# A change to a kernel

A Trainium2 kernel in raw Bass. Each change is traced through the code before it is run; then its result is given, and at the end why.

## The inputs

From the reference program:

~~~python
kernel_name = 'mk_adj_resnorm_d2_adj_r2_614c04'
~~~

The reference program's inputs, by name, type and shape:

~~~text
x: float32 [8, 1024, 128]
adj: float32 [1024, 1024]
L0_gnn_Theta1: float32 [640, 128]
L0_gnn_bias: float32 [128]
L1_gnn_W: float32 [128, 128]
L1_gnn_a_src: float32 [128, 1]
L1_gnn_a_dst: float32 [128, 1]
~~~

## The kernel

This version passes the check below.

~~~python
from contextlib import ExitStack
import concourse.bass as bass
from concourse import mybir
F32, F32R, BF16, U8 = mybir.dt.float32, mybir.dt.float32r, mybir.dt.bfloat16, mybir.dt.uint8
ALU = mybir.AluOpType
ACT = mybir.ActivationFunctionType
P = 128
B, N, F = 8, 1024, 128
K = N // P
PAIR = 2
GROUPS = B // PAIR
SLOTS = 2 * K
STEPS = PAIR * K
RING = 8
HB, MB = 2, 3
FIRST = HB + 3
BANK = 512
HW = F + 3
PVW = F + 1
PV_PER_BANK = BANK // PVW
PV_BANKS = -(-K // PV_PER_BANK)
ALPHA, EPS, MASKED = 0.2, 1e-5, -1e30
XT_TILE, D_TILE = 0, (2, 7)
MAXES = {0: (0, (0,)), 1: (0, (1, 2, 3)), 2: (0, (4, 5, 6, 7)),
         8: (1, (0, 1)), 9: (1, (2, 3)), 10: (1, (4, 5)), 11: (1, (6, 7))}
STEPS_IN = {5: (0,), 6: (1,), 8: (2,), 9: (3,), 10: (4, 5), 11: (6,), 12: (7,), 13: (8,), 14: (9,)}
PV_IN = {8: (0,), 9: (1,), 10: (2,), 11: (3, 4), 12: (5,), 13: (6, 7)}
OLD_PV_IN = {0: (11,), 1: (12, 13), 2: (14,), 3: (15,)}
POOL_BLOCKS = (1, 3, 5)
MADE, MULTIPLIED = 10, 8
SUMS_SLOT = 14
H1_SLOT = 4
OLD_SUMS_SLOT, OLD_OUT_SLOT = 4, 6
def on_pool(s):
    return s % K in POOL_BLOCKS
def nth(s):
    return sum(on_pool(e) == on_pool(s) for e in range(s))
class Signal:
    def __init__(self, sem, per, first, unit=1):
        self.sem, self.per, self.first, self.unit = sem, per, first, unit
    def level(self, t, i):
        return (t - self.first) * (self.per * self.unit) + (i + 1) * self.unit
def wait(eng, signal, t, i, up=None):
    level = signal.level(t, i)
    if up is not None:
        if not isinstance(level, int):
            register = eng.alloc_register()
            eng.reg_mov(register, level)
            level = register
        eng.wait_ge(up, 1)
    eng.wait_ge(signal.sem, level)
    if up is not None and not isinstance(level, int):
        eng.free_register(level)
def chebyshev_then_attention(nc, x, xt, adj, adjt, theta, bias, w, wt, a_src, a_dst, ident_in, out):
    with ExitStack() as ctx:
        def sb(name, shape, dt=F32):
            return ctx.enter_context(nc.sbuf_tensor(name, shape, dt))
        def sem(name):
            return ctx.enter_context(nc.semaphore(name))
        a_hi = sb("a_hi", [P, K, N], F32R)
        a_lo = sb("a_lo", [P, K, N], F32R)
        neg = sb("neg", [P, K, N], BF16)
        mask_t = sb("mask_t", [P, K - len(POOL_BLOCKS), N], U8)
        neg_t = sb("neg_t", [P, len(POOL_BLOCKS), N], BF16)
        y_hi = sb("y_hi", [P, K, PAIR * F], F32R)
        y_lo = sb("y_lo", [P, K, PAIR * F], F32R)
        z_hi = sb("z_hi", [P, K, PAIR * F], F32R)
        z_lo = sb("z_lo", [P, K, PAIR * F], F32R)
        xt_sb = sb("xt_sb", [P, K, PAIR, P])
        xn = sb("xn", [P, PAIR, K, F])
        xres = sb("xres", [P, PAIR, K, F])
        haug = sb("haug", [P, PAIR, K, HW])
        rows_ab = sb("rows_ab", [P, PAIR, 2, N])
        ring = sb("ring", [P, RING, N])
        ident = sb("ident", [P, P])
        t24 = sb("t24", [P, F])
        t13 = sb("t13", [P, F])
        t0 = sb("t0", [P, F])
        w_aug = sb("w_aug", [P, F + 2])
        ones = sb("ones", [P, P], F32R)
        bias_r = sb("bias_r", [P, F], F32R)
        minus_half = sb("minus_half", [P, K])
        stats1 = sb("stats1", [P, PAIR, 6])
        mv1 = sb("mv1", [P, K, PAIR, 2])
        rstd1 = sb("rstd1", [P, K, PAIR])
        nmr1 = sb("nmr1", [P, K, PAIR])
        stats2 = sb("stats2", [P, K, 6])
        mv2 = sb("mv2", [P, PAIR, K, 2])
        rstd2 = sb("rstd2", [P, PAIR, K])
        nmr2 = sb("nmr2", [P, PAIR, K])
        d_col = sb("d_col", [P, PAIR, K])
        d02 = sb("d02", [P, PAIR, K])
        dmax = sb("dmax", [P, K])
        ab_col = sb("ab_col", [P, PAIR, 2, K])
        rsum = sb("rsum", [P, PAIR, K])
        hop_ps = ctx.enter_context(nc.psum_tensor("hop_ps", [P, HB, BANK], F32))
        misc_ps = ctx.enter_context(nc.psum_tensor("misc_ps", [P, MB, BANK], F32))
        pv_ps = ctx.enter_context(nc.psum_tensor("pv_ps", [P, PV_BANKS, BANK], F32))
        d_row = nc.dram_tensor("d_row", [PAIR, P, K], F32, kind="Internal").ap()
        ab_row = nc.dram_tensor("ab_row", [PAIR, 2, P, K], F32, kind="Internal").ap()
        consts_in, theta_in = sem("consts_in"), sem("theta_in")
        a_in = [sem(f"a_in{k}") for k in range(K)]
        at_in = [sem(f"at_in{k}") for k in range(K)]
        a_hi_done, a_lo_done, neg_done, mask_done = sem("a_hi_done"), sem("a_lo_done"), sem("neg_done"), sem("mask_done")
        theta_done, wa_mm, w_done, half_done, bias_done, dve_setup = (
            sem("theta_done"), sem("wa_mm"), sem("w_done"), sem("half_done"), sem("bias_done"), sem("dve_setup"))
        xt_in = [Signal(sem(f"xt_in{c}"), 1, 0, 16) for c in range(K)]
        x_in = Signal(sem("x_in"), 1, 0, 16)
        y_mm, y_hi_done, y_lo_done = (Signal(sem(s), K, 0) for s in ("y_mm", "y_hi_done", "y_lo_done"))
        hop_mm = Signal(sem("hop_mm"), SLOTS, 0)
        z_hi_done, z_lo_done = (Signal(sem(s), K, 0) for s in ("z_hi_done", "z_lo_done"))
        x1_done, bn1_done, mv1_done, eps1_done, rstd1_done, nmr1_done, xn_done = (
            Signal(sem(s), K, 0) for s in ("x1_done", "bn1_done", "mv1_done", "eps1_done", "rstd1_done", "nmr1_done", "xn_done"))
        tr_mm, xt_ev, h_mm, h_ev = (Signal(sem(s), K, 0) for s in ("tr_mm", "xt_ev", "h_mm", "h_ev"))
        xres_in = [Signal(sem(f"xres_in{b}"), 1, 0, 16) for b in range(PAIR)]
        d_ready, ab_ready = (Signal(sem(s), PAIR, 0) for s in ("d_ready", "ab_ready"))
        d_out, ab_out = (Signal(sem(s), PAIR, 0, 16) for s in ("d_out", "ab_out"))
        d_in = [Signal(sem(f"d_in{b}"), 1, 0, 16) for b in range(PAIR)]
        a_row_in = [Signal(sem(f"a_row_in{b}"), 1, 0, 16) for b in range(PAIR)]
        b_row_in = [Signal(sem(f"b_row_in{b}"), 1, 0, 16) for b in range(PAIR)]
        max_done, logit_done, m_done = Signal(sem("max_done"), STEPS, 0), Signal(sem("logit_done"), PAIR, 0), Signal(sem("m_done"), PAIR, 0)
        t2_done, z_done, pv_mm = (
            Signal(sem(s), STEPS, 0) for s in ("t2_done", "z_done", "pv_mm"))
        on_dve = STEPS - PAIR * len(POOL_BLOCKS)
        exp_done = (Signal(sem("exp_done"), on_dve, 0), Signal(sem("masked_exp_done"), STEPS - on_dve, 0))
        zm_done, p_done = Signal(sem("zm_done"), STEPS - on_dve, 0), Signal(sem("p_done"), on_dve, 0)
        rsum_done, elu_done, w_sum, y_done, bn2_done, mv2_done, eps2_done, rstd2_done, nmr2_done, out_done = (
            Signal(sem(s), PAIR, 0) for s in
            ("rsum_done", "elu_done", "w_sum", "y_done", "bn2_done", "mv2_done", "eps2_done", "rstd2_done", "nmr2_done", "out_done"))
        out_stored = [Signal(sem(f"out_stored{b}"), 1, 0, 16) for b in range(PAIR)]
        def passes(eng, one_pass):
            one_pass(0, True, False, False)
            one_pass(1, True, True, False)
            with eng.Fori(2, GROUPS) as t:
                one_pass(t, True, True, True)
            one_pass(GROUPS, False, True, True)
            one_pass(GROUPS + 1, False, False, True)
        def misc_free(eng, t, pos, layer0):
            prev = pos - MB
            if prev >= 2 * K:
                wait(eng, h_ev, t - 1, prev - 2 * K)
            elif prev >= K:
                wait(eng, xt_ev, t - 1, prev - K)
            elif prev >= 0 and layer0:
                wait(eng, y_lo_done, t, prev)
        def hop_bank(t, slot):
            if isinstance(t, int) and t == 0 and HB <= slot < FIRST:
                return pv_ps[:, slot - HB, 0:PAIR * F]
            return hop_ps[:, slot % HB, 0:PAIR * F]
        block = ctx.enter_context(nc.Block())
        @block.sync
        def _(sp):
            for c in range(1, K, 2):
                sp.dma_start(xt_sb[:, c], xt[0][:, c]).then_inc(xt_in[c].sem, 16)
            for k in range(K):
                sp.dma_start(ring[:, k, :], adj[:, k, :]).then_inc(a_in[k], 16)
            for dst, src in ((ident[:], ident_in), (w_aug[:, 0:F], w)):
                sp.dma_start(dst, src).then_inc(consts_in, 16)
            sp.dma_start(xres[:, 1, 0, :], wt).then_inc(consts_in, 16)
            sp.dma_start(xres[:, 1, 1, 0:1], a_src).then_inc(consts_in, 16)
            sp.dma_start(xres[:, 1, 1, 1:2], a_dst).then_inc(consts_in, 16)
            sp.dma_start(xres[0:1, 1, 2, :], bias).then_inc(consts_in, 16)
            sp.dma_start(xres[1:2, 1, 2, :], bias).then_inc(consts_in, 16)
            sp.dma_start(xn[:], x[0]).then_inc(x_in.sem, 16)
            for k in range(K):
                sp.wait_ge(a_hi_done, k + 1)
                sp.wait_ge(a_lo_done, k + 1)
                sp.wait_ge(neg_done, k + 1)
                sp.dma_start(ring[:, k, :], adjt[:, k, :]).then_inc(at_in[k], 16)
            def d_to_dram(u, b):
                wait(sp, d_ready, u, b)
                sp.dma_start(d_row[b], d_col[:, b, :]).then_inc(d_out.sem, 16)
            def d_to_all(u, b):
                wait(sp, d_out, u, b)
                sp.dma_start(ring[:, D_TILE[b], :],
                             d_row[b].rearrange("(o p) k -> o (p k)", o=1).broadcast_to([P, N])).then_inc(d_in[b].sem, 16)
            def ab_to_dram(u, b):
                wait(sp, ab_ready, u, b)
                sp.dma_start(ab_row[b].rearrange("a p k -> p a k"), ab_col[:, b]).then_inc(ab_out.sem, 16)
            def ab_to_all(u, b, old):
                if old:
                    wait(sp, out_stored[b], u - 1, 0, theta_done)
                wait(sp, ab_out, u, b)
                for a, signal in ((1, b_row_in), (0, a_row_in)):
                    sp.dma_start(rows_ab[:, b, a], ab_row[b, a].rearrange("(o p) k -> o (p k)", o=1).broadcast_to([P, N])
                                 ).then_inc(signal[b].sem, 16)
            def x_to_residual(u, b, old):
                if old:
                    wait(sp, y_done, u - 1, b, theta_done)
                wait(sp, xn_done, u, K - 1)
                sp.dma_start(xres[:, b], xn[:, b]).then_inc(xres_in[b].sem, 16)
            def one_pass(t, layer0, new, old):
                if not new:
                    return
                u = t - 1
                d_to_dram(u, 0)
                d_to_all(u, 0)
                x_to_residual(u, 0, old)
                ab_to_dram(u, 0)
                ab_to_all(u, 0, old)
                d_to_dram(u, 1)
                d_to_all(u, 1)
                x_to_residual(u, 1, old)
                if layer0:
                    for b in range(PAIR):
                        wait(sp, xres_in[b], u, 0, theta_done)
                    wait(sp, tr_mm, u, K - 1)
                    sp.dma_start(xn[:], x[t]).then_inc(x_in.sem, 16)
                ab_to_dram(u, 1)
                ab_to_all(u, 1, old)
            passes(sp, one_pass)
            for b in range(PAIR):
                wait(sp, out_stored[b], GROUPS - 1, 0)
        @block.gpsimd
        def _(pool):
            nc.gpsimd.memset(minus_half[:], -0.5).then_inc(half_done, 1)
            pool.wait_ge(half_done, 1)
            def rstd1_of(t, c):
                wait(pool, mv1_done, t, c, half_done)
                nc.gpsimd.tensor_scalar(rstd1[:, c, :], mv1[:, c, :, 1], EPS, 1.0, ALU.add, ALU.mult)
                nc.gpsimd.tensor_scalar(nmr1[:, c, :], mv1[:, c, :, 0], -1.0, 0.0, ALU.mult, ALU.add).then_inc(eps1_done.sem, 1)
                wait(pool, eps1_done, t, c)
                nc.gpsimd.tensor_tensor(rstd1[:, c, :], rstd1[:, c, :], minus_half[:, 0:PAIR], ALU.pow).then_inc(rstd1_done.sem, 1)
                wait(pool, rstd1_done, t, c)
                nc.gpsimd.tensor_tensor(nmr1[:, c, :], nmr1[:, c, :], rstd1[:, c, :], ALU.mult).then_inc(nmr1_done.sem, 1)
            def norm2_of(t, b):
                wait(pool, mv2_done, t, b, half_done)
                nc.gpsimd.tensor_scalar(rstd2[:, b], mv2[:, b, :, 1], EPS, 1.0, ALU.add, ALU.mult)
                nc.gpsimd.tensor_scalar(nmr2[:, b], mv2[:, b, :, 0], -1.0, 0.0, ALU.mult, ALU.add).then_inc(eps2_done.sem, 1)
                wait(pool, eps2_done, t, b)
                nc.gpsimd.tensor_tensor(rstd2[:, b], rstd2[:, b], minus_half[:, 0:K], ALU.pow).then_inc(rstd2_done.sem, 1)
                wait(pool, rstd2_done, t, b)
                nc.gpsimd.tensor_tensor(nmr2[:, b], nmr2[:, b], rstd2[:, b], ALU.mult).then_inc(nmr2_done.sem, 1)
            def store(t, b):
                wait(pool, out_done, t, b, half_done)
                pool.dma_start(out[t][:, b], rows_ab[:, b, 0, :].rearrange("p (k f) -> p k f", k=K)).then_inc(out_stored[b].sem, 16)
            def mask_z(t, s):
                if on_pool(s):
                    wait(pool, z_done, t, s)
                    nc.gpsimd.tensor_tensor(ring[:, s % RING, :], ring[:, s % RING, :], neg_t[:, nth(s % K), :],
                                            ALU.add).then_inc(zm_done.sem, 1)
            def one_pass(t, layer0, new, old):
                u, o = t - 1, t - 2
                if old:
                    mask_z(o, 11)
                    mask_z(o, 13)
                    norm2_of(o, 0)
                    store(o, 0)
                for slot in range(SLOTS):
                    if old and slot == OLD_OUT_SLOT + 2:
                        norm2_of(o, 1)
                    if new:
                        for s in STEPS_IN.get(slot, ()):
                            mask_z(u, s)
                    if old and slot == OLD_OUT_SLOT + 3:
                        store(o, 1)
                    if layer0 and slot >= K:
                        rstd1_of(t, slot - K)
            passes(pool, one_pass)
        @block.scalar
        def _(act):
            act.dma_start(xres[:, 0, 0:5, :], theta).then_inc(theta_in, 16)
            for c in range(0, K, 2):
                act.dma_start(xt_sb[:, c], xt[0][:, c]).then_inc(xt_in[c].sem, 16)
            def split_a_hi(k):
                act.wait_ge(a_in[k], 16)
                nc.scalar.copy(a_hi[:, k, :], ring[:, k, :]).then_inc(a_hi_done, 1)
            def copy_y_hi(t, c):
                wait(act, y_mm, t, c)
                if not (isinstance(t, int) and t == 0):
                    wait(act, hop_mm, t - 1, K - 1)
                nc.scalar.copy(y_hi[:, c, :], misc_ps[:, c % MB, 0:PAIR * F]).then_inc(y_hi_done.sem, 1)
            def copy_z_hi(t, c):
                wait(act, hop_mm, t, c)
                if not (isinstance(t, int) and t == 0):
                    wait(act, hop_mm, t - 1, SLOTS - 1)
                nc.scalar.copy(z_hi[:, c, :], hop_bank(t, c)).then_inc(z_hi_done.sem, 1)
            def normalise0(t, c):
                wait(act, nmr1_done, t, c)
                for b in range(PAIR):
                    last = nc.scalar.activation(xn[:, b, c, :], xn[:, b, c, :], ACT.Identity,
                                                bias=nmr1[:, c, b:b + 1], scale=rstd1[:, c, b:b + 1])
                last.then_inc(xn_done.sem, 1)
            def next_xt(t, c):
                wait(act, hop_mm, t, K + c)
                act.dma_start(xt_sb[:, c], xt[(t + 1) % GROUPS][:, c]).then_inc(xt_in[c].sem, 16)
            def second_branch(t, s, old=True):
                b, k = divmod(s, K)
                if k == 0:
                    wait(act, b_row_in[b], t, 0)
                if s == XT_TILE + 1:
                    wait(act, h_mm, t, K - 1)
                elif s == D_TILE[1]:
                    wait(act, max_done, t, STEPS - 1)
                elif s >= RING:
                    wait(act, pv_mm, t, s - RING)
                elif s >= MULTIPLIED - RING and old:
                    wait(act, pv_mm, t - 1, s + STEPS - RING)
                nc.scalar.activation(ring[:, s % RING, :].rearrange("p (k q) -> p k q", k=K),
                                     rows_ab[:, b, 1].rearrange("p (q k) -> p k q", k=K),
                                     ACT.Identity, bias=d02[:, b, k:k + 1], scale=1.0).then_inc(t2_done.sem, 1)
            def exp(t, s):
                if on_pool(s):
                    wait(act, zm_done, t, nth(s))
                else:
                    wait(act, z_done, t, s)
                nc.scalar.activation(ring[:, s % RING, :], ring[:, s % RING, :], ACT.Exp).then_inc(exp_done[on_pool(s)].sem, 1)
            def elu_parts(t, b):
                wait(act, rsum_done, t, b)
                flat = rows_ab[:, b]
                for i in range(K):
                    src = pv_ps[:, i // PV_PER_BANK, (i % PV_PER_BANK) * PVW + 1:(i % PV_PER_BANK + 1) * PVW]
                    nc.scalar.activation(flat[:, 0, i * F:(i + 1) * F], src, ACT.Relu, scale=rsum[:, b, i:i + 1])
                    last = nc.scalar.activation(flat[:, 1, i * F:(i + 1) * F], src, ACT.Exp, scale=rsum[:, b, i:i + 1])
                last.then_inc(elu_done.sem, 1)
            def copy_xt(u, c):
                wait(act, tr_mm, u, c)
                nc.scalar.copy(ring[:, XT_TILE:XT_TILE + PAIR, c * P:(c + 1) * P],
                               misc_ps[:, (K + c) % MB, 0:PAIR * P].rearrange("p (b q) -> p b q", b=PAIR)).then_inc(xt_ev.sem, 1)
            def copy_h(u, i):
                b, half = divmod(i, K // 2)
                wait(act, h_mm, u, i)
                nc.scalar.copy(haug[:, b, 2 * half:2 * half + 2, 1:HW],
                               misc_ps[:, (2 * K + i) % MB, :].rearrange("p (e n) -> p e n", e=2)[:, :, 0:F + 2]
                               ).then_inc(h_ev.sem, 1)
            def make(u, slot, old):
                for s in STEPS_IN.get(slot, ()):
                    if s == 0:
                        second_branch(u, 0, old)
                    if s + 1 < K:
                        second_branch(u, s + 1, old)
                    if not on_pool(s):
                        exp(u, s)
                    if s + 1 >= K:
                        second_branch(u, s + 1, old)
            def normalise1(t, b):
                wait(act, nmr2_done, t, b)
                for k in range(K):
                    y = rows_ab[:, b, 0, k * F:(k + 1) * F]
                    last = nc.scalar.activation(y, y, ACT.Identity, bias=nmr2[:, b, k:k + 1], scale=rstd2[:, b, k:k + 1])
                last.then_inc(out_done.sem, 1)
            def one_pass(t, layer0, new, old):
                u, o = t - 1, t - 2
                if new and not layer0:
                    normalise0(u, K - 1)
                if layer0:
                    for c in range(K):
                        copy_y_hi(t, c)
                        if new and c == MB - 1:
                            normalise0(u, K - 1)
                        if old and c == K // 2:
                            second_branch(o, 11)
                    if not new:
                        for k in range(K):
                            split_a_hi(k)
                elif old:
                    second_branch(o, 11)
                if old:
                    exp(o, 10)
                    second_branch(o, 12)
                if new:
                    for c in range(K):
                        copy_xt(u, c)
                if old:
                    second_branch(o, 13)
                    exp(o, 11)
                    exp(o, 12)
                if new:
                    for i in range(K // 2):
                        copy_h(u, i)
                if old:
                    second_branch(o, 14)
                for slot in range(SLOTS):
                    if new and slot == H1_SLOT:
                        for i in range(K // 2, K):
                            copy_h(u, i)
                    if layer0 and slot < K:
                        copy_z_hi(t, slot)
                    if slot == K and not new and layer0:
                        act.wait_ge(wa_mm, 1)
                        nc.scalar.copy(w_aug[:, F:F + 2], pv_ps[:, 0, 0:2]).then_inc(w_done, 1)
                    if new:
                        for s in STEPS_IN.get(slot - 1, ()):
                            if on_pool(s):
                                exp(u, s)
                    if old:
                        if slot == 0:
                            second_branch(o, 15)
                            exp(o, 13)
                            exp(o, 14)
                        if slot == 1:
                            normalise1(o, 0)
                            exp(o, 15)
                        if slot == OLD_SUMS_SLOT:
                            elu_parts(o, 1)
                        if slot == OLD_OUT_SLOT + 2:
                            normalise1(o, 1)
                    if new:
                        if slot == SUMS_SLOT:
                            elu_parts(u, 0)
                        make(u, slot, old)
                    if layer0 and slot > K:
                        normalise0(t, slot - K - 1)
                        next_xt(t, slot - K - 1)
                if layer0:
                    next_xt(t, K - 1)
            passes(act, one_pass)
            for c in range(K):
                wait(act, xt_in[c], GROUPS, 0)
        @block.tensor
        def _(pe):
            def w_a():
                pe.wait_ge(consts_in, 16 * 7)
                nc.tensor.matmul(pv_ps[:, 0, 0:2], xres[:, 1, 0, :], xres[:, 1, 1, 0:2], start=True, stop=True).then_inc(wa_mm, 1)
            pe.wait_ge(theta_done, 3)
            def transpose_x(t, c, layer0):
                wait(pe, xn_done, t - 1, c)
                misc_free(pe, t, K + c, layer0)
                for b in range(PAIR):
                    mm = nc.tensor.transpose(misc_ps[:, (K + c) % MB, b * P:(b + 1) * P], xn[:, b, c, :], ident[:])
                mm.then_inc(tr_mm.sem, 1)
            def project_h(t, i):
                b, half = divmod(i, K // 2)
                wait(pe, xt_ev, t - 1, 2 * half + 1)
                misc_free(pe, t, 2 * K + i, True)
                for e in range(2):
                    k = 2 * half + e
                    mm = nc.tensor.matmul(misc_ps[:, (2 * K + i) % MB, e * 256:e * 256 + F + 2],
                                          ring[:, XT_TILE + b, k * P:(k + 1) * P], w_aug[:], start=True, stop=True)
                mm.then_inc(h_mm.sem, 1)
            def project_y(t, c):
                wait(pe, xt_in[c], t, 0)
                misc_free(pe, t, c, True)
                for b in range(PAIR):
                    mm = nc.tensor.matmul(misc_ps[:, c % MB, b * F:(b + 1) * F], xt_sb[:, c, b, :], t24[:],
                                          start=True, stop=True)
                mm.then_inc(y_mm.sem, 1)
            def hop(t, first, together):
                second = first >= K
                hi, lo = (z_hi, z_lo) if second else (y_hi, y_lo)
                th = t0 if second else t13
                prev = first - HB
                if isinstance(t, int) and t == 0 and FIRST <= first < FIRST + HB:
                    prev = HB - 1
                if prev >= K:
                    wait(pe, x1_done, t, prev - K)
                elif prev >= 0:
                    wait(pe, z_lo_done, t, prev)
                elif not (isinstance(t, int) and t == 0):
                    wait(pe, x1_done, t - 1, prev + K)
                for k in range(K):
                    if first % K == 0:
                        wait(pe, z_lo_done if second else y_lo_done, t, k)
                    if isinstance(t, int) and first == 0:
                        pe.wait_ge(a_hi_done, k + 1)
                        pe.wait_ge(a_lo_done, k + 1)
                    for slot in range(first, first + together):
                        c = slot % K
                        dst = hop_bank(t, slot)
                        for n, (sta, mov) in enumerate(((a_hi, hi), (a_hi, lo), (a_lo, hi))):
                            last = k == K - 1 and n == 2
                            if last:
                                for b in range(PAIR):
                                    nc.tensor.matmul(dst[:, b * F:(b + 1) * F], xt_sb[:, c, b, :], th[:],
                                                     start=False, stop=False)
                                if second:
                                    nc.tensor.matmul(dst.rearrange("p (b f) -> p b f", b=PAIR), ones[:],
                                                     bias_r[:].unsqueeze(1).broadcast_to([P, PAIR, F]), start=False, stop=False)
                            mm = nc.tensor.matmul(dst, sta[:, k, c * P:(c + 1) * P], mov[:, k, :],
                                                  start=(k == 0 and n == 0), stop=last)
                        if k == K - 1:
                            mm.then_inc(hop_mm.sem, 1)
            def pv(t, s, old=True):
                b, k = divmod(s, K)
                wait(pe, exp_done[1] if on_pool(s) else p_done, t, nth(s))
                if s == K:
                    wait(pe, elu_done, t, 0)
                if s == 0 and old:
                    wait(pe, elu_done, t - 1, 1)
                for i in range(K):
                    bank, at = divmod(i, PV_PER_BANK)
                    mm = nc.tensor.matmul(pv_ps[:, bank, at * PVW:(at + 1) * PVW],
                                          ring[:, s % RING, i * P:(i + 1) * P], haug[:, b, k, 0:PVW],
                                          start=(k == 0 and at == 0), stop=(k == K - 1), skip_group_check=True)
                mm.then_inc(pv_mm.sem, 1)
            def one_pass(t, layer0, new, old):
                u, o = t - 1, t - 2
                if layer0:
                    for c in range(K):
                        project_y(t, c)
                if old:
                    pv(o, 8)
                    pv(o, 9)
                if new:
                    pe.wait_ge(w_done, 1)
                    for c in range(K):
                        transpose_x(t, c, layer0)
                if old:
                    pv(o, 10)
                if new:
                    for i in range(K // 2):
                        project_h(t, i)
                for slot in range(SLOTS):
                    if new and slot == H1_SLOT:
                        for i in range(K // 2, K):
                            project_h(t, i)
                    if layer0 and not new and slot == 0:
                        hop(t, 0, FIRST)
                    elif layer0 and (new or slot >= FIRST):
                        hop(t, slot, 1)
                    if layer0 and not new and slot == K:
                        w_a()
                    if old:
                        for s in OLD_PV_IN.get(slot, ()):
                            pv(o, s)
                    if new:
                        for s in PV_IN.get(slot, ()):
                            pv(u, s, old)
            passes(pe, one_pass)
        @block.vector
        def _(dve):
            v = nc.vector
            chain = [0]
            def link(ins):
                chain[0] += 1
                ins.then_inc(dve_setup, 1)
                dve.wait_ge(dve_setup, chain[0])
            dve.wait_ge(theta_in, 16)
            th = xres[:, 0]
            link(v.tensor_tensor(t24[:], th[:, 2, :], th[:, 4, :], ALU.add))
            v.tensor_tensor(t0[:], th[:, 0, :], t24[:], ALU.subtract).then_inc(theta_done, 1)
            v.tensor_tensor(t13[:], th[:, 1, :], th[:, 3, :], ALU.add).then_inc(theta_done, 1)
            dve.wait_ge(theta_done, 2)
            v.tensor_scalar(t24[:], t24[:], 2.0, None, ALU.mult).then_inc(theta_done, 1)
            def constants():
                dve.wait_ge(consts_in, 16 * 7)
                link(v.memset(haug[:, :, :, 0:1], 1.0))
                link(v.memset(xres[:, 1, 3, :], 1.0))
                link(v.tensor_copy(ones[:], xres[:, 1, 3, :]))
                link(v.memset(xres[:, 1, 4, :], 0.0))
                link(v.tensor_copy(bias_r[:, 0:F], xres[:, 1, 4, :]))
                two = slice(0, 2)
                link(v.tensor_copy(bias_r[two, 0:F], xres[two, 1, 2, :]))
                link(v.tensor_tensor(xres[two, 1, 3, :], xres[two, 1, 2, :], bias_r[two, 0:F].bitcast(F32), ALU.subtract))
                link(v.tensor_scalar(xres[two, 1, 4, :], bias_r[two, 0:F].bitcast(F32), ident[two, 0:1], None, ALU.mult))
                link(v.scalar_tensor_tensor(bias_r[two, 0:F], xres[two, 1, 3, :], ident[two, 1:2],
                                            xres[two, 1, 4, :], ALU.mult, ALU.add))
            def split_a_lo(k):
                dve.wait_ge(a_hi_done, k + 1)
                v.tensor_tensor(a_lo[:, k, :], ring[:, k, :], a_hi[:, k, :].bitcast(F32), ALU.subtract).then_inc(a_lo_done, 1)
            def neg_of(k):
                dve.wait_ge(a_lo_done, k + 1)
                link(v.tensor_scalar(neg[:, k, :], ring[:, k, :], 0.0, MASKED, ALU.is_le, ALU.mult))
                diag = ring[:, k, k * P:(k + 1) * P]
                link(v.tensor_tensor(diag, diag, ident[:], ALU.add))
                v.tensor_scalar(neg[:, k, k * P:(k + 1) * P], diag, 0.0, MASKED, ALU.is_le, ALU.mult).then_inc(neg_done, 1)
            def mask_of(k):
                to, ops = (neg_t, (MASKED, ALU.is_le, ALU.mult)) if on_pool(k) else (mask_t, (None, ALU.is_gt))
                dve.wait_ge(at_in[k], 16)
                link(v.tensor_scalar(to[:, nth(k), :], ring[:, k, :], 0.0, *ops))
                diag = ring[:, k, k * P:(k + 1) * P]
                link(v.tensor_tensor(diag, diag, ident[:], ALU.add))
                v.tensor_scalar(to[:, nth(k), k * P:(k + 1) * P], diag, 0.0, *ops).then_inc(mask_done, 1)
            def sub_y_lo(t, c):
                wait(dve, y_hi_done, t, c)
                v.tensor_tensor(y_lo[:, c, :], misc_ps[:, c % MB, 0:PAIR * F], y_hi[:, c, :].bitcast(F32),
                                ALU.subtract).then_inc(y_lo_done.sem, 1)
            def sub_z_lo(t, c):
                wait(dve, z_hi_done, t, c)
                v.tensor_tensor(z_lo[:, c, :], hop_bank(t, c), z_hi[:, c, :].bitcast(F32),
                                ALU.subtract).then_inc(z_lo_done.sem, 1)
            def residual0(t, c):
                if c == 0:
                    wait(dve, x_in, t, 0)
                wait(dve, hop_mm, t, K + c)
                v.scalar_tensor_tensor(xn[:, :, c, :], hop_ps[:, c % HB, 0:PAIR * F].rearrange("p (b f) -> p b f", b=PAIR),
                                       0.0, xn[:, :, c, :], ALU.max, ALU.add).then_inc(x1_done.sem, 1)
                wait(dve, x1_done, t, c)
                for b in range(PAIR):
                    last = v.bn_stats(stats1[:, b, :], xn[:, b, c, :])
                last.then_inc(bn1_done.sem, 1)
                wait(dve, bn1_done, t, c, theta_done)
                for b in range(PAIR):
                    last = v.bn_aggr(mv1[:, c, b, :], stats1[:, b, :])
                last.then_inc(mv1_done.sem, 1)
            def d_columns(t, b):
                wait(dve, h_ev, t, (b + 1) * K // 2 - 1)
                v.tensor_copy(d_col[:, b, :], haug[:, b, :, F + 2])
                v.tensor_scalar(d02[:, b, :], haug[:, b, :, F + 2], ALPHA, None, ALU.mult).then_inc(d_ready.sem, 1)
            def masked_max(t, b, k):
                if k == 0:
                    wait(dve, d_in[b], t, 0, theta_done)
                v.tensor_tensor_reduce(rows_ab[:, b, 1, :].rearrange("p (k q) -> p k q", k=K),
                                       neg[:, k, :].rearrange("p (k q) -> p k q", k=K),
                                       ring[:, D_TILE[b], :].rearrange("p (q k) -> p k q", k=K),
                                       1.0, 4 * MASKED, ALU.add, ALU.max, dmax[:, k:k + 1]).then_inc(max_done.sem, 1)
                wait(dve, max_done, t, b * K + k, theta_done)
            def ab_columns(t, b):
                s = haug[:, b, :, F + 1]
                v.tensor_tensor(dmax[:], s, dmax[:], ALU.add).then_inc(logit_done.sem, 1)
                wait(dve, logit_done, t, b)
                v.scalar_tensor_tensor(dmax[:], dmax[:], ALPHA, dmax[:], ALU.mult, ALU.max).then_inc(m_done.sem, 1)
                wait(dve, m_done, t, b)
                v.tensor_tensor(ab_col[:, b, 0, :], s, dmax[:], ALU.subtract)
                v.scalar_tensor_tensor(ab_col[:, b, 1, :], s, ALPHA, dmax[:], ALU.mult, ALU.subtract).then_inc(ab_ready.sem, 1)
            def exponent(t, s):
                b, k = divmod(s, K)
                if k == 0:
                    wait(dve, a_row_in[b], t, 0)
                wait(dve, t2_done, t, s)
                tile = ring[:, s % RING, :].rearrange("p (k q) -> p k q", k=K)
                v.scalar_tensor_tensor(tile, rows_ab[:, b, 0].rearrange("p (q k) -> p k q", k=K),
                                       haug[:, b, k, F + 2:F + 3], tile, ALU.add, ALU.max).then_inc(z_done.sem, 1)
            def mask_p(t, s):
                if not on_pool(s):
                    wait(dve, exp_done[0], t, nth(s))
                    v.tensor_tensor(ring[:, s % RING, :], ring[:, s % RING, :], mask_t[:, nth(s % K), :],
                                    ALU.min).then_inc(p_done.sem, 1)
            def row_sums(t, b):
                wait(dve, pv_mm, t, (b + 1) * K - 1)
                for bank in range(PV_BANKS):
                    lo, hi = bank * PV_PER_BANK, min(K, (bank + 1) * PV_PER_BANK)
                    last = v.reciprocal(rsum[:, b, lo:hi], pv_ps[:, bank, 0:(hi - lo - 1) * PVW + 1:PVW])
                last.then_inc(rsum_done.sem, 1)
            def residual1(t, b):
                wait(dve, elu_done, t, b)
                wait(dve, xres_in[b], t, 0)
                x1, relu, e = xres[:, b].rearrange("p k f -> p (k f)"), rows_ab[:, b, 0, :], rows_ab[:, b, 1, :]
                v.scalar_tensor_tensor(e, e, 1.0, x1, ALU.min, ALU.add).then_inc(w_sum.sem, 1)
                wait(dve, w_sum, t, b)
                v.scalar_tensor_tensor(relu, relu, -1.0, e, ALU.add, ALU.add).then_inc(y_done.sem, 1)
            def moments1(t, b):
                wait(dve, y_done, t, b)
                for k in range(K):
                    last = v.bn_stats(stats2[:, k, :], rows_ab[:, b, 0, k * F:(k + 1) * F])
                last.then_inc(bn2_done.sem, 1)
                wait(dve, bn2_done, t, b, theta_done)
                for k in range(K):
                    last = v.bn_aggr(mv2[:, b, k, :], stats2[:, k, :])
                last.then_inc(mv2_done.sem, 1)
            def make(u, slot):
                for s in STEPS_IN.get(slot, ()):
                    exponent(u, s)
                    if s and s != K:
                        mask_p(u, s - 1)
            def one_pass(t, layer0, new, old):
                u, o = t - 1, t - 2
                if layer0:
                    for c in range(K):
                        sub_y_lo(t, c)
                    if not new:
                        for k in range(K):
                            split_a_lo(k)
                if old:
                    exponent(o, 10)
                    exponent(o, 11)
                    mask_p(o, 10)
                    residual1(o, 0)
                    exponent(o, 12)
                    mask_p(o, 11)
                    exponent(o, 13)
                    mask_p(o, 12)
                if new:
                    d_columns(u, 0)
                for slot in range(SLOTS):
                    if layer0 and slot < K:
                        sub_z_lo(t, slot)
                    if layer0 and not new:
                        if slot == 0:
                            constants()
                        (neg_of if slot < K else mask_of)(slot % K)
                    if old:
                        if slot < 2:
                            exponent(o, 14 + slot)
                        if slot < 3:
                            mask_p(o, 13 + slot)
                        if slot == 0:
                            moments1(o, 0)
                        if slot == OLD_SUMS_SLOT:
                            row_sums(o, 1)
                        if slot == OLD_OUT_SLOT + 1:
                            moments1(o, 1)
                    if new:
                        if slot == H1_SLOT + 1:
                            d_columns(u, 1)
                        if slot in MAXES:
                            b, blocks = MAXES[slot]
                            for k in blocks:
                                masked_max(u, b, k)
                            if blocks[-1] == K - 1:
                                ab_columns(u, b)
                        if slot == SUMS_SLOT:
                            row_sums(u, 0)
                        make(u, slot)
                    if old and slot == OLD_OUT_SLOT:
                        residual1(o, 1)
                    if layer0 and slot >= K:
                        residual0(t, slot - K)
                    if new and K - 1 in STEPS_IN.get(slot, ()):
                        mask_p(u, K - 1)
            passes(dve, one_pass)
def kernel(**inputs):
    import numpy as np
    import concourse.bacc as bacc
    from concourse.bass_utils import run_bass_kernel_spmd
    x, adj = np.asarray(inputs["x"]), np.asarray(inputs["adj"])
    theta, w = np.asarray(inputs["L0_gnn_Theta1"]), np.asarray(inputs["L1_gnn_W"])
    blocks = theta.shape[0] // F
    by_block = lambda a: a.reshape(P, K, P, K).transpose(0, 1, 3, 2).reshape(P, K, N)
    laid = {
        "x": x.reshape(GROUPS, PAIR, P, K, F).transpose(0, 2, 1, 3, 4),
        "xt": x.reshape(GROUPS, PAIR, P, K, F).transpose(0, 4, 3, 1, 2),
        "adj": by_block(adj),
        "adjt": by_block(adj.T),
        "theta": theta.reshape(blocks, F, F).transpose(1, 0, 2),
        "bias": np.asarray(inputs["L0_gnn_bias"]).reshape(1, F),
        "w": w,
        "wt": w.T,
        "a_src": np.asarray(inputs["L1_gnn_a_src"]),
        "a_dst": np.asarray(inputs["L1_gnn_a_dst"]),
        "ident_in": np.eye(P, dtype=np.float32),
    }
    laid = {name: np.ascontiguousarray(a) for name, a in laid.items()}
    nc = bacc.Bacc("TRN2", target_bir_lowering=False, num_devices=1)
    aps = {name: nc.dram_tensor(f"in_{name}", a.shape, mybir.dt.from_np(a.dtype), kind="ExternalInput").ap()
           for name, a in laid.items()}
    out = nc.dram_tensor("out_0", [GROUPS, P, PAIR, K, F], F32, kind="ExternalOutput").ap()
    chebyshev_then_attention(nc, out=out, **aps)
    r = run_bass_kernel_spmd(nc, [{f"in_{name}": a for name, a in laid.items()}], core_ids=[0])
    got = np.asarray(r.results[0]["out_0"])
    return got.reshape(GROUPS, P, PAIR, K, F).transpose(0, 2, 1, 3, 4).reshape(B, N, F)
~~~

## The check

Each version is built for the chip and then run in the instruction-level simulator with its race detector on. The run must end, and the outputs must be finite and agree with the reference within bounds. A version can fail by a data race, a semaphore race, a deadlock, NaN or inf, wrong values, a read of memory that it has not written, or a refusal by the build. The simulator fills memory that was never written with NaN and refuses most reads of bytes that still belong to an earlier tile.

## Change 1, to the kernel above

~~~diff
--- before.py
+++ after.py
@@ -21,16 +21,22 @@
 PV_BANKS = -(-K // PV_PER_BANK)
 ALPHA, EPS, MASKED = 0.2, 1e-5, -1e30
 XT_TILE, D_TILE = 0, (2, 7)
-MAXES = {0: (0, (0,)), 1: (0, (1, 2, 3)), 2: (0, (4, 5, 6, 7)),
-         8: (1, (0, 1)), 9: (1, (2, 3)), 10: (1, (4, 5)), 11: (1, (6, 7))}
-STEPS_IN = {5: (0,), 6: (1,), 8: (2,), 9: (3,), 10: (4, 5), 11: (6,), 12: (7,), 13: (8,), 14: (9,)}
-PV_IN = {8: (0,), 9: (1,), 10: (2,), 11: (3, 4), 12: (5,), 13: (6, 7)}
+BESIDE_LAYER0 = dict(
+    maxes={0: (0, (0,)), 1: (0, (1, 2, 3)), 2: (0, (4, 5, 6, 7)),
+           8: (1, (0, 1)), 9: (1, (2, 3)), 10: (1, (4, 5)), 11: (1, (6, 7))},
+    steps={5: (0,), 6: (1,), 8: (2,), 9: (3,), 10: (4, 5), 11: (6,), 12: (7,), 13: (8,), 14: (9,)},
+    products={8: (0,), 9: (1,), 10: (2,), 11: (3, 4), 12: (5,), 13: (6, 7)},
+    sums=14, old_out=6, old_moments=7)
+ALONE = dict(
+    maxes={3: (0, (0, 1, 2, 3)), 4: (0, (4, 5, 6, 7)), 6: (1, (0, 1)), 7: (1, (2, 3)), 8: (1, (4, 5)), 9: (1, (6, 7))},
+    steps={6: (0,), 7: (1,), 8: (2,), 9: (3,), 10: (4,), 11: (5,), 12: (6,), 13: (7,), 14: (8,), 15: (9,)},
+    products={7: (0,), 8: (1,), 9: (2,), 10: (3,), 11: (4,), 12: (5,), 13: (6,), 14: (7,)},
+    sums=15, old_out=5, old_moments=5)
 OLD_PV_IN = {0: (11,), 1: (12, 13), 2: (14,), 3: (15,)}
 POOL_BLOCKS = (1, 3, 5)
 MADE, MULTIPLIED = 10, 8
-SUMS_SLOT = 14
 H1_SLOT = 4
-OLD_SUMS_SLOT, OLD_OUT_SLOT = 4, 6
+OLD_SUMS_SLOT = 4
 def on_pool(s):
     return s % K in POOL_BLOCKS
 def nth(s):
@@ -196,10 +202,14 @@
                 d_to_dram(u, 0)
                 d_to_all(u, 0)
                 x_to_residual(u, 0, old)
+                if not layer0:
+                    d_to_dram(u, 1)
+                    d_to_all(u, 1)
                 ab_to_dram(u, 0)
                 ab_to_all(u, 0, old)
-                d_to_dram(u, 1)
-                d_to_all(u, 1)
+                if layer0:
+                    d_to_dram(u, 1)
+                    d_to_all(u, 1)
                 x_to_residual(u, 1, old)
                 if layer0:
                     for b in range(PAIR):
@@ -241,18 +251,19 @@
                                             ALU.add).then_inc(zm_done.sem, 1)
             def one_pass(t, layer0, new, old):
                 u, o = t - 1, t - 2
+                plan = BESIDE_LAYER0 if layer0 else ALONE
                 if old:
                     mask_z(o, 11)
                     mask_z(o, 13)
                     norm2_of(o, 0)
                     store(o, 0)
                 for slot in range(SLOTS):
-                    if old and slot == OLD_OUT_SLOT + 2:
+                    if old and slot == plan["old_moments"] + 1:
                         norm2_of(o, 1)
                     if new:
-                        for s in STEPS_IN.get(slot, ()):
+                        for s in plan["steps"].get(slot, ()):
                             mask_z(u, s)
-                    if old and slot == OLD_OUT_SLOT + 3:
+                    if old and slot == plan["old_moments"] + 2:
                         store(o, 1)
                     if layer0 and slot >= K:
                         rstd1_of(t, slot - K)
@@ -323,8 +334,8 @@
                 nc.scalar.copy(haug[:, b, 2 * half:2 * half + 2, 1:HW],
                                misc_ps[:, (2 * K + i) % MB, :].rearrange("p (e n) -> p e n", e=2)[:, :, 0:F + 2]
                                ).then_inc(h_ev.sem, 1)
-            def make(u, slot, old):
-                for s in STEPS_IN.get(slot, ()):
+            def make(u, plan, slot, old):
+                for s in plan["steps"].get(slot, ()):
                     if s == 0:
                         second_branch(u, 0, old)
                     if s + 1 < K:
@@ -341,6 +352,7 @@
                 last.then_inc(out_done.sem, 1)
             def one_pass(t, layer0, new, old):
                 u, o = t - 1, t - 2
+                plan = BESIDE_LAYER0 if layer0 else ALONE
                 if new and not layer0:
                     normalise0(u, K - 1)
                 if layer0:
@@ -380,7 +392,7 @@
                         act.wait_ge(wa_mm, 1)
                         nc.scalar.copy(w_aug[:, F:F + 2], pv_ps[:, 0, 0:2]).then_inc(w_done, 1)
                     if new:
-                        for s in STEPS_IN.get(slot - 1, ()):
+                        for s in plan["steps"].get(slot - 1, ()):
                             if on_pool(s):
                                 exp(u, s)
                     if old:
@@ -389,19 +401,19 @@
                             exp(o, 13)
                             exp(o, 14)
                         if slot == 1:
+                            exp(o, 15)
                             normalise1(o, 0)
-                            exp(o, 15)
                         if slot == OLD_SUMS_SLOT:
                             elu_parts(o, 1)
-                        if slot == OLD_OUT_SLOT + 2:
+                        if slot == plan["old_moments"] + 1:
                             normalise1(o, 1)
                     if new:
-                        if slot == SUMS_SLOT:
+                        if slot == plan["sums"]:
                             elu_parts(u, 0)
-                        make(u, slot, old)
+                        make(u, plan, slot, old)
                     if layer0 and slot > K:
+                        next_xt(t, slot - K - 1)
                         normalise0(t, slot - K - 1)
-                        next_xt(t, slot - K - 1)
                 if layer0:
                     next_xt(t, K - 1)
             passes(act, one_pass)
@@ -485,6 +497,7 @@
                 mm.then_inc(pv_mm.sem, 1)
             def one_pass(t, layer0, new, old):
                 u, o = t - 1, t - 2
+                plan = BESIDE_LAYER0 if layer0 else ALONE
                 if layer0:
                     for c in range(K):
                         project_y(t, c)
@@ -514,7 +527,7 @@
                         for s in OLD_PV_IN.get(slot, ()):
                             pv(o, s)
                     if new:
-                        for s in PV_IN.get(slot, ()):
+                        for s in plan["products"].get(slot, ()):
                             pv(u, s, old)
             passes(pe, one_pass)
         @block.vector
@@ -638,13 +651,14 @@
                 for k in range(K):
                     last = v.bn_aggr(mv2[:, b, k, :], stats2[:, k, :])
                 last.then_inc(mv2_done.sem, 1)
-            def make(u, slot):
-                for s in STEPS_IN.get(slot, ()):
+            def make(u, plan, slot):
+                for s in plan["steps"].get(slot, ()):
                     exponent(u, s)
                     if s and s != K:
                         mask_p(u, s - 1)
             def one_pass(t, layer0, new, old):
                 u, o = t - 1, t - 2
+                plan = BESIDE_LAYER0 if layer0 else ALONE
                 if layer0:
                     for c in range(K):
                         sub_y_lo(t, c)
@@ -678,25 +692,25 @@
                             moments1(o, 0)
                         if slot == OLD_SUMS_SLOT:
                             row_sums(o, 1)
-                        if slot == OLD_OUT_SLOT + 1:
+                        if slot == plan["old_moments"]:
                             moments1(o, 1)
                     if new:
-                        if slot == H1_SLOT + 1:
+                        if slot == H1_SLOT + layer0:
                             d_columns(u, 1)
-                        if slot in MAXES:
-                            b, blocks = MAXES[slot]
+                        if slot in plan["maxes"]:
+                            b, blocks = plan["maxes"][slot]
                             for k in blocks:
                                 masked_max(u, b, k)
                             if blocks[-1] == K - 1:
                                 ab_columns(u, b)
-                        if slot == SUMS_SLOT:
+                        if slot == plan["sums"]:
                             row_sums(u, 0)
-                        make(u, slot)
-                    if old and slot == OLD_OUT_SLOT:
+                        make(u, plan, slot)
+                    if old and slot == plan["old_out"]:
                         residual1(o, 1)
                     if layer0 and slot >= K:
                         residual0(t, slot - K)
-                    if new and K - 1 in STEPS_IN.get(slot, ()):
+                    if new and K - 1 in plan["steps"].get(slot, ()):
                         mask_p(u, K - 1)
             passes(dve, one_pass)
 def kernel(**inputs):
~~~

### Trace

1. Hunks in order.
 - Constants: `MAXES`, `STEPS_IN`, `PV_IN`, `SUMS_SLOT`, `OLD_OUT_SLOT` become two dicts, `BESIDE_LAYER0` (old numbers, `old_out=6, old_moments=7`) and `ALONE` (`old_out=5, old_moments=5`).
 - SP: in the pass without layer 0, `d_to_dram(u, 1)` and `d_to_all(u, 1)` move ahead of `ab_to_dram(u, 0)`. They touch d_col, d_row, ring tile 7, d_ready, d_out, d_in[1].
 - Pool: mask_z, norm2_of, store take their slots from the plan.
 - ACT: make, the pool exps, normalise1 and elu_parts use the plan; `exp(o, 15)` moves ahead of `normalise1(o, 0)`; `next_xt` moves ahead of `normalise0`.
 - PE: products come from the plan.
 - DVE: `d_columns(u, 1)` sits at `H1_SLOT + layer0`; maxes, sums, steps, moments and residual come from the plan.

2. Which passes use `ALONE`? `passes` calls `one_pass(0, True, False, False)`, `one_pass(1, True, True, False)`, the loop with t = 2, 3 and layer0 True, then `one_pass(4, False, True, True)` and `one_pass(5, False, False, True)`. `ALONE` therefore rules t = 4 (u = 3, o = 2) and t = 5 (o = 3). For t = 0 to 3 the numbers equal the old ones: sums 14, residual 6, moments 7, norm2 and normalise1 at 8, store at 9, and d_columns at 4 + True = 5.

3. ACT reorder in passes 0 to 3: can `next_xt` first overwrite xt_sb too early? It starts with `wait(act, hop_mm, t, K + c)`. Block c is read by project_y(t, c), hop slot c and hop slot K + c, all on PE, and matmuls complete in program order, so the K + c increment covers all three. Could it stall ACT? The following `normalise0` needs nmr1_done, which needs residual0, which itself waits for the same hop_mm level. No new wait enters the cycle.

4. ACT reorder `exp(o, 15)` before `normalise1(o, 0)`. Step 15 has 15 % 8 = 7, not a Pool block, so it waits z_done level for s = 15. DVE issues exponent(o, 15) at slot 1, after t2_done 15 from ACT's slot 0. DVE's slot 0 has exponent 14, mask_p(13), which is empty because 5 is a Pool block, and moments1(o, 0), which waits y_done(o, 0) from residual1(o, 0) before the slots; beside layer 0 it also has sub_z_lo(t, 0) and masked_max(u, 0, 0). Nothing there needs normalise1, so exp 15 is reachable. It writes ring slot 7, while normalise1 writes rows_ab[:, 0, 0]; the two are disjoint.

5. SP order at t = 4: SP now blocks on d_ready(3, 1) before ab_to_dram(3, 0). DVE at slot 4 runs row_sums(2, 1), then `d_columns(u, 1)` (4 + False = 4), then maxes 4 to 7 and `ab_columns(u, 0)`. So d_ready comes before ab_ready, matching SP. d_columns waits h_ev(3, 7), which ACT's copy_h at the head of slot 4 gives once PE's project_h at slot 4 has run. PE reaches that after pv(2, 15) at slot 3. This closes.

6. Does d_to_all(3, 1) overwrite ring tile 7 while pv(2, 15) still reads it? pv(2, 15) precedes project_h i = 4..7 on PE in program order; those matmuls feed h_ev, then d_columns, d_ready, d_out and the broadcast. The chain covers the read.

7. The b = 0 maxima at slot 3: masked_max(3, 0, k) writes rows_ab[:, 0, 1] and reads ring tile 2. `wait(dve, d_in[b], t, 0, theta_done)` covers tile 2. The earlier reader of rows_ab[:, 0, 1], residual1(2, 0), ran on DVE and its y_done was waited for in moments1(2, 0). Closed by that wait.

8. Now the old group's second half at t = 4 on DVE. In each slot the code reads in this order: the `if old:` block with `if slot == plan["old_moments"]: moments1(o, 1)`, then the `if new:` block, and only after it `if old and slot == plan["old_out"]: residual1(o, 1)`. In `ALONE` both keys are 5. At slot 5, then, is moments1(2, 1) issued ahead of residual1(2, 1)?

9. It is. moments1 begins with `wait(dve, y_done, t, b)`. y_done is `Signal(..., PAIR, 0)`, so its level for t = 2, b = 1 is 2·2 + 2 = 6. Every increment of y_done sits in residual1: `...ALU.add, ALU.add).then_inc(y_done.sem, 1)`. By t = 4 groups 0 and 1 have given four, and residual1(2, 0), which runs before the slots, gives the fifth. The sixth is residual1(2, 1), placed behind the wait on the same DVE stream.

10. Could another engine supply the sixth, or does residual1(2, 1) run earlier? No other `.then_inc(y_done.sem` appears, and no earlier slot of t = 4 equals 5. SP's use of y_done is only a wait. In the old text residual1 was at slot 6 and moments1 at slot 7, so the order within a slot did not matter; with 5 and 5 it does. DVE stops at value 5 against a wait for 6.

11. What follows the stop: Pool's norm2_of(2, 1) at slot 6 waits mv2_done, which never comes; ACT's `exp`s for group 3 need z_done from DVE, PE's products need p_done, and SP's last waits on out_stored never pass. At t = 5 the same 5/5 order would stop DVE again for o = 3.

12. Does anything go wrong earlier? Passes 0 to 3 differ only by the moves closed in steps 3 and 4. At t = 4 up to slot 5, residual1(2, 1)'s input elu_done and row_sums(2, 1) at slot 4 are unchanged, and steps 5 to 7 found order. Operands and shapes are those already in use, and no buffer is added.

13. Weighing: the stop at slot 5 of pass 4 is certain on every schedule, since a single in-order stream waits for its own later instruction. No race found in the earlier slots competes with it. The forecast is a deadlock, with DVE waiting for y_done to reach 6.

Verdict before the run: it deadlocks (chance of passing: 2 in 100).

### Result

The version deadlocked.

~~~text
DeadlockException: Deadlock detected!
simulate(): machine quiescent with 26 timeline(s) still parked — deadlock:
  core 0 I-1416: parked on SemWait { wait: SyncWait { sync_type: semaphore, id: 184, ant_name: Some("nmr2_done"), wait_mode: sem_ge_imm, wait_value: Some(6), wait_reg: None }, receive_overhead_ns: 8 }
  core 0 I-246: parked on SemWait { wait: SyncWait { sync_type: semaphore, id: 179, ant_name: Some("y_done"), wait_mode: sem_ge_imm, wait_value: Some(6), wait_reg: None }, receive_overhead_ns: 0 }
  core 0 I-3616: parked on SemWait { wait: SyncWait { sync_type: semaphore, id: 175, ant_name: Some("p_done"), wait_mode: sem_ge_imm, wait_value: Some(31), wait_reg: None }, receive_overhead_ns: 12 }
  core 0 I-4784: parked on SemWait { wait: SyncWait { sync_type: semaphore, id: 179, ant_name: Some("y_done"), wait_mode: sem_ge_imm, wait_value: Some(6), wait_reg: None }, receive_overhead_ns: 7 }
[cut]
~~~

## Trying a fix

Steps 8 to 10 found it: `y_done` parked at 6 is `moments1(2, 1)` ahead of `residual1(2, 1)`; `nmr2_done` 6 follows. Moments need a later slot. Also, Pool step 9 at slot 15 never gets its slot-16 `exp`; it must enter by slot 14. The message is cut.

~~~diff
--- before.py
+++ after.py
@@ -30,7 +30,7 @@
 ALONE = dict(
     maxes={3: (0, (0, 1, 2, 3)), 4: (0, (4, 5, 6, 7)), 6: (1, (0, 1)), 7: (1, (2, 3)), 8: (1, (4, 5)), 9: (1, (6, 7))},
-    steps={6: (0,), 7: (1,), 8: (2,), 9: (3,), 10: (4,), 11: (5,), 12: (6,), 13: (7,), 14: (8,), 15: (9,)},
+    steps={6: (0,), 7: (1,), 8: (2,), 9: (3,), 10: (4,), 11: (5,), 12: (6,), 13: (7,), 14: (8, 9)},
     products={7: (0,), 8: (1,), 9: (2,), 10: (3,), 11: (4,), 12: (5,), 13: (6,), 14: (7,)},
-    sums=15, old_out=5, old_moments=5)
+    sums=15, old_out=5, old_moments=6)
 OLD_PV_IN = {0: (11,), 1: (12, 13), 2: (14,), 3: (15,)}
 POOL_BLOCKS = (1, 3, 5)
~~~

The residual at slot 5 now precedes the moments at 6; Pool and ACT follow at 7 and the store at 8 through the same key. Step 9 is made at slot 14, so slot 15 issues its `exp` before `elu_parts(3, 0)`. Its tile waits for `pv_mm` of step 1, already issued at slot 8. The remaining risk is an unnoticed order in the rest of `ALONE`, which the first deadlock hid; a pass is likely. Chance of passing: 90 in 100.

The patched version passed the check.

The pass confirms the two edits together; neither was run alone, nor the patched version on a chip. The patch cures both faults and adds no extra wait. It gives up slot 5 for the last moments, which still come before the old slot 7, and a slot of its own for step 9. The cause's "it must enter by slot 14" is too strong: an `exp(3, 9)` issued after the slots would also supply it.

## Why change 1 failed

A wait and the increment that feeds it, on one in-order stream, need the increment first. The Trainium skill's page on PSUM makes VectorE a strict FIFO, so a chip would hang too (not run). Before the change, slots 6 and 7 kept the residual ahead.

The lookup by `slot - 1` is the only place that issues `exp(3, 9)`, so that entry needs a slot after its own. The old table ended at 14. Without `exp(3, 9)`, `exp_done[1]` gets 23 increments where `pv(3, 13)` waits for 24.

The trace in hindsight. The forecast was right. Step 8 decided it with the order of the two calls inside slot 5, and steps 9 and 10 with the count; the message confirms them. Step 11 named the engines downstream.

The trace missed the lost `exp(3, 9)` of `steps` slot 15, which the first hang hides (not run alone); step 12 looked only for faults before slot 5. The patched version does not have it. The printed result does not test the orders accepted in steps 5 to 7 separately, but the patched version keeps those lines and passes.

To carry over. When a schedule table is retimed, check for two entries sharing a slot that the in-slot code order still issues producer before waiter, and that each entry which is served through a lookup by `slot - 1` still has a later slot, or code after the loop, that serves it.
